# A change to a kernel

A Trainium2 kernel in raw Bass. Each change is traced through the code before it is run; then its result is given, and at the end why.

## The inputs

From the reference program:

~~~python
kernel_name = 'mk_early_fusion_embed_d2_tok_img1024_r4_03e2ab'
~~~

The reference program's inputs, by name, type and shape:

~~~text
x: float32 [16, 256, 256, 1]
x_txt: int32 [16, 32]
L0_tok_Wa: float32 [1024, 1]
L0_tok_ba: float32 [1]
L0_tok_Wd1: float32 [3072, 3]
L0_tok_bd1: float32 [3]
L0_tok_Wd2: float32 [12288, 3]
L0_tok_bd2: float32 [3]
L0_tok_Wd3: float32 [49152, 3]
L0_tok_bd3: float32 [3]
L0_txt_weight: float32 [50257, 256]
L0_txt_lora_A: float32 [50257, 8]
L0_txt_lora_B: float32 [8, 256]
L0_attn_Wq: float32 [256, 1024]
L0_attn_bq: float32 [1024]
L0_attn_Wk: float32 [256, 1024]
L0_attn_bk: float32 [1024]
L0_attn_Wv: float32 [256, 1024]
L0_attn_bv: float32 [1024]
L0_attn_Wo: float32 [1024, 256]
L0_attn_bo: float32 [256]
L0_ffn_g1: float32 [256]
L0_ffn_Wq: float32 [256, 256]
L0_ffn_Wdkv: float32 [256, 128]
L0_ffn_Wuk: float32 [128, 256]
L0_ffn_Wuv: float32 [128, 256]
L0_ffn_Wo: float32 [256, 256]
L0_ffn_g2: float32 [256]
L0_ffn_gate_w: float32 [256, 8]
L0_ffn_w1: float32 [8, 256, 512]
L0_ffn_w2: float32 [8, 512, 256]
L1_attn_U: float32 [256, 32]
L1_ffn_gate_w: float32 [256, 16]
L1_ffn_gate_b: float32 [16]
L1_ffn_ew1: float32 [16, 256, 512]
L1_ffn_ew3: float32 [16, 256, 512]
L1_ffn_ew2: float32 [16, 512, 256]
L1_ffn_sw1: float32 [2, 256, 512]
L1_ffn_sw3: float32 [2, 256, 512]
L1_ffn_sw2: float32 [2, 512, 256]
~~~

## The kernel

This version passes the check below. Parts that the changes do not touch are left out, as marked.

~~~python
from contextlib import ExitStack
import concourse.bass as bass
import numpy as np
from concourse import mybir
ALU = mybir.AluOpType
ACT = mybir.ActivationFunctionType
AX = mybir.AxisListType
F32 = mybir.dt.float32
F32R = mybir.dt.float32r
BF16 = mybir.dt.bfloat16
I32 = mybir.dt.int32
B, IMG, TXT, D = 16, 256, 32, 256
S = IMG + TXT
TR = 96
NJ = S // TR
NT = B * NJ
# ... lines 17 to 21 left out
class Tally:
    def __init__(self, sem, per, ahead=0):
        self.sem, self.per, self.ahead = sem, per, ahead
    def now(self, b, n):
        assert isinstance(b, int) or self.ahead + n > 0
        return b * self.per + (self.ahead + n)
    def before(self, b, n):
        assert self.ahead + n > self.per
        return b * self.per + (self.ahead + n - self.per)
def wait(eng, tally, b, n):
    if isinstance(b, int) and b * tally.per + tally.ahead + n <= 0:
        return
    eng.wait_ge(tally.sem, tally.now(b, n))
class Chain:
    def __init__(self, eng, sem):
        self.eng, self.sem, self.n = eng, sem, 0
# ... lines 38 to 41 left out
class LoopChain:
    def __init__(self, eng, sem, per, ahead=0):
        self.eng, self.tally, self.n = eng, Tally(sem, per, ahead), 0
    def start(self, b):
        self.b, self.n = b, 0
    def link(self, ins):
        ins.then_inc(self.tally.sem, 1)
        self.n += 1
        assert self.n <= self.tally.per
        self.eng.wait_ge(self.tally.sem, self.tally.now(self.b, self.n))
    def end(self):
        assert self.n == self.tally.per, self.n
def slot(b, j=None):
    return bass.ds(b * NJ, NJ) if j is None else bass.ds(b * NJ + j, 1)
# ... lines 56 to 69 left out
def stage_front(nc, A, keep, sem, sb, pb):
# ... lines 71 to 111 left out
    x_rows = A["x"].rearrange("b (i r) w o -> (b i) r (w o)", r=8)
    h0_img = h0.rearrange("(b s) d -> b s d", b=B)
    with nc.Block() as block:
        @block.sync
        def _(sp):
            for t in range(NI):
                sp.dma_start(xt[:, t], x_rows[t * 128:(t + 1) * 128]).then_inc(img_in[t], 16)
            for lv, name in enumerate(("L0_tok_Wd3", "L0_tok_Wd2", "L0_tok_Wd1")):
                src = A[name].rearrange("(c p q) k -> p c (q k)", c=3, p=32)
                for m in range(4):
                    sp.dma_start(w_band[lv][32 * m:32 * m + 32], src).then_inc(weights_in, 16)
            for m in range(4):
                sp.dma_start(w_app[32 * m:32 * m + 32], A["L0_tok_Wa"].rearrange("(p q) k -> p (q k)", p=32)).then_inc(weights_in, 16)
# ... lines 125 to 132 left out
        def _(act):
            act.dma_start(tok_id[:, :], A["x_txt"].rearrange("b s -> (b s)").rearrange("(q p) -> p q", p=128),
                          allow_slow_non_contiguous=True).then_inc(ids_in, 16)
            act.dma_start(lora_b[:, :], A["L0_txt_lora_B"]).then_inc(small_in, 16)
            for name, a, n in (("L0_tok_bd3", 0, 3), ("L0_tok_bd2", 3, 3), ("L0_tok_bd1", 6, 3), ("L0_tok_ba", 9, 1)):
                act.dma_start(bias[:, a:a + n], A[name].partition_broadcast(128)).then_inc(small_in, 16)
# ... lines 139 to 146 left out
        def _(pool):
# ... lines 148 to 159 left out
            for q in range(4):
                rows = bass.IndirectOffsetOnAxis(ap=tok_id[:, q:q + 1], axis=0)
                pool.indirect_dma_start(lora[:, q], None, A["L0_txt_lora_A"], rows).then_inc(lora_in, 16)
                pool.indirect_dma_start(text[:, q], None, A["L0_txt_weight"], rows).then_inc(text_in, 16)
# ... lines 164 to 181 left out
        def _(dve):
# ... lines 183 to 200 left out
            for t in range(NI):
                dve.wait_ge(img_in[t], 16)
                analysis(t)
                for lv in range(3):
                    for k in range(3):
# ... lines 206 to 210 left out
                        dve.sem_inc(dots_done, 1)
                ch.link(dve.tensor_tensor_reduce(scratch[:, 0:32], coarse[:, t], w_app[:, :], 0.125, 0.0,
                                                 ALU.mult, ALU.add, dots[:, t, 9:10]))
                dve.sem_inc(dots_done, 1)
# ... lines 215 to 228 left out
            dve.sem_inc(z_ready, 1)
# ... lines 230 to 257 left out
            for t in range(NI):
# ... lines 259 to 264 left out
                dve.sem_inc(rows_done, 1)
# ... lines 266 to 322 left out
        at = self.gw * (hd % self.pack)
# ... lines 324 to 435 left out
class Ring:
# ... lines 437 to 441 left out
    def claim(self, pe, b, u):
        v = u - len(self.banks)
        t, n = self.freed[v % len(self.freed)]
        wait(pe, t, b, n if v >= 0 else n - t.per)
# ... lines 446 to 450 left out
class Norm:
# ... lines 452 to 458 left out
    def dve_stats(self, dve, src, at):
# ... lines 460 to 462 left out
        dve.sem_inc(self.stats_seen, 1)
# ... lines 464 to 482 left out
def at_now(b):
    return lambda tally, n: tally.now(b, n)
def at_first(tally, n):
    return n
def at_second(tally, n):
    return tally.per + n
def at_turn(b):
    return lambda tally, n: tally.now(b, n)
def stage_attention(nc, A, keep, sem, sb, pb):
    h, ident = keep["h"], keep["ident"]
    NH, HD = 16, 64
    E = NH * HD
# ... lines 495 to 510 left out
    raw = sb("raw", [128, 2, E], F32)
# ... lines 512 to 550 left out
    raw_in = [sem(f"attn_raw_in{u}") for u in range(2)]
# ... lines 552 to 555 left out
    with nc.Block() as block:
        @block.sync
        def _(sp):
# ... lines 559 to 561 left out
            blocks = [rows_of(A["L0_attn_" + name])[:, k] for name, w, k, scale in raws]
            for i in range(2):
                sp.dma_start(raw[:, i], blocks[i]).then_inc(raw_in[i], 16)
            for t, name in ((bq, "bq"), (bk, "bk"), (bv, "bv")):
                sp.dma_start(t[:, :], column(A["L0_attn_" + name], 128), allow_slow_non_contiguous=True).then_inc(w_in, 16)
            sp.dma_start(wo[:, :, :], rows_of(A["L0_attn_Wo"])).then_inc(w_in, 16)
            sp.dma_start(bo[:, :], A["L0_attn_bo"].partition_broadcast(1)).then_inc(w_in, 16)
            for i in range(2, len(raws)):
                sp.wait_ge(raw_low, i - 1)
                sp.dma_start(raw[:, i % 2], blocks[i]).then_inc(raw_in[i % 2], 16)
# ... lines 572 to 590 left out
        def _(act):
            for i, (name, w, k, scale) in enumerate(raws):
                act.wait_ge(raw_in[i % 2], 16 * (i // 2 + 1))
                act.activation(w[:, 0, k], raw[:, i % 2], ACT.Copy, scale=scale).then_inc(raw_high, 1)
# ... lines 595 to 714 left out
        def _(dve):
            dve.wait_ge(h_in[0], 16)
            dve.sem_inc(h_done.sem, h_done.ahead)
# ... lines 718 to 738 left out
            for i, (name, w, k, scale) in enumerate(raws):
                dve.wait_ge(raw_high, i + 1)
                dve.scalar_tensor_tensor(out=w[:, 1, k], in0=raw[:, i % 2], scalar=scale, in1=w[:, 0, k].bitcast(F32),
# ... lines 742 to 771 left out
            next_tile = lambda b: lambda j: h[:, slot(b + 1, j)]
# ... lines 773 to 784 left out
def stage_latent(nc, A, keep, sem, sb, pb):
# ... lines 786 to 788 left out
    NE = 8
# ... lines 790 to 828 left out
        for n, at in (("q", q_at), ("k", k_at), ("v", v_at)):
# ... lines 830 to 838 left out
    c_done, q_done, k_done, v_done = (Tally(sem("l" + n), per) for n, per in
# ... lines 840 to 852 left out
    c_full, q_full, k_full, v_full = (Tally(sem("l" + n), per) for n, per in
# ... lines 854 to 870 left out
    with nc.Block() as block:
        @block.sync
        def _(sp):
            sp.dma_start(wq0[:, :, :], rows_of(A["L0_ffn_Wq"])).then_inc(w_in, 16)
            sp.dma_start(wdkv[:, :, :], rows_of(A["L0_ffn_Wdkv"])).then_inc(w_in, 16)
            sp.dma_start(wuk0[:, :], A["L0_ffn_Wuk"]).then_inc(w_in, 16)
            sp.dma_start(wuv0[:, :], A["L0_ffn_Wuv"]).then_inc(w_in, 16)
            sp.dma_start(gate[:, :, :], rows_of(A["L0_ffn_gate_w"])).then_inc(w_in, 16)
            sp.dma_start(g1[:, :], column(A["L0_ffn_g1"], 128), allow_slow_non_contiguous=True).then_inc(w_in, 16)
            sp.dma_start(g2[:, :], A["L0_ffn_g2"].partition_broadcast(TR)).then_inc(w_in, 16)
            sp.wait_ge(padded, 1)
            wo_rows = A["L0_ffn_Wo"].rearrange("(g i p) d -> i p g d", i=128 // HP, p=HD)
# ... lines 883 to 885 left out
        def _(pool):
# ... lines 887 to 899 left out
            with pool.Fori(0, B) as b:
# ... lines 901 to 903 left out
                pool.sem_inc(pool_seen, 1)
                pool.tensor_tensor(h[:, slot(b)], h[:, slot(b)], rows[:, slot(b)], ALU.add).then_inc(h_done.sem, 1)
                pool.wait_ge(h_done.sem, h_done.now(b, 1))
                pool.wait_ge(t_done.sem, t_done.now(b, NJ))
                pool.sem_inc(pool_seen, 1)
                pool.tensor_tensor(rows[:, slot(b)], t_rows[:, :, :], zero[:, :, :], ALU.add).then_inc(rows_done.sem, 1)
        @block.scalar
        def _(act):
            act.sem_inc(t_t_done.sem, t_t_done.ahead)
# ... lines 913 to 942 left out
            late = {9: lambda act, b: mean_squares(lambda j: rows[:, slot(b + 1, j)], mean_sq, at_turn(b), xn_done, sq_done),
                    R_AT: lambda act, b: copies("r", r_t, turned_r, r_t_done, at_turn(b), g1),
                    O_AT + 1: lambda act, b: mean_squares(lambda j: rows[:, slot(b, j)], mean_sq2, at_turn(b), x1_done, sq2_done),
# ... lines 946 to 949 left out
        def _(pe):
# ... lines 951 to 999 left out
            def result(pe, b):
# ... lines 1001 to 1047 left out
            late = {R_AT: lambda pe, b: turn(xr, xr_done, turned_r, "r", at_turn(b), b), C_AT: project_c, O_AT: result,
# ... lines 1049 to 1052 left out
        def _(dve):
            dve.sem_inc(x1_done.sem, x1_done.ahead)
            dve.sem_inc(logits_done.sem, logits_done.ahead)
# ... lines 1056 to 1088 left out
            def add(dve, b):
                for j in range(NJ):
                    dve.wait_ge(out_full.sem, out_full.now(b, j + 1))
                    to = rows[:, slot(b, j)]
                    dve.tensor_tensor(to, ring.bank(at_use("o", j))[0:TR, 0:D].unsqueeze(1), to, ALU.add).then_inc(x1_done.sem, 1)
            def routed_rows(dve, b):
                dve.wait_ge(rms2.done.sem, rms2.done.now(b, 1))
                for j in range(NJ):
                    dve.scalar_tensor_tensor(out=t_rows[:, j:j + 1], in0=rows[:, slot(b, j)], scalar=rms2.inv[:, j:j + 1],
                                             in1=g2[:, :].unsqueeze(1), op0=ALU.mult, op1=ALU.mult).then_inc(t_done.sem, 1)
            def logits_copy(dve, b):
                dve.wait_ge(gated.sem, gated.now(b, 1))
                dve.tensor_copy(logits[:, slot(b)], ring.bank(at_use("g", 0))[0:TR, 0:NJ * NE].rearrange("p (j e) -> p j e", e=NE))\
                   .then_inc(logits_done.sem, 1)
            next_tile = lambda b: lambda j: h[:, slot(b + 1, j)]
            next_row = lambda b: lambda j: rows[:, slot(b + 1, j)]
# ... lines 1105 to 1121 left out
class Routing:
    def __init__(self, sem, sb, pb, name, n_experts, slots):
# ... lines 1124 to 1139 left out
        self.slot = slots
# ... lines 1141 to 1145 left out
        self.mask_ready, self.counted = sem(name + "_mask_ready"), sem(name + "_counted")
# ... lines 1147 to 1158 left out
        for i, (src, to) in enumerate(((scores, self.first), (self.work[:, :, :], self.second))):
# ... lines 1160 to 1175 left out
    def dve_places(self, dve, ch):
        self.n_counts += 1
        dve.sem_inc(self.mask_ready, 1)
# ... lines 1179 to 1194 left out
        ch.link(dve.tensor_reduce(to, self.pick[:, :, :], AX.X, ALU.add))
class Experts:
    def __init__(self, nc, sem, sb, pb, name, tile_rows, turns, per_set, gated, fixed=False, n_raw=2, n_x=2):
        self.r, self.n, self.turns, self.per_set, self.gated, self.fixed = tile_rows, 3 * tile_rows, turns, per_set, gated, fixed
        self.ct = f = 2 * per_set
        self.n_x = n_x
        r, n = self.r, self.n
        self.x = sb(name + "_x", [r, n_x, 3, D], F32)
        self.x_t = sb(name + "_x_t", [128, 2, 2, KD, n], F32R)
        shapes = [[KD, 512], [KD, 512], [4, D]] if gated else [[KD, 512], [4, D]]
        self.pieces = range(len(shapes))
        sets = 1 if fixed else 2
        self.w = [sb(f"{name}_w{p}", [128, sets, 2, *shape], F32R) for p, shape in enumerate(shapes)]
        self.raw = [sb(f"{name}_raw{i}", [128, 1024], F32) for i in range(n_raw)]
        self.act = sb(name + "_act", [128, 2, n], F32)
        self.hid_a = sb(name + "_hid_a", [128, 2, 2, 2, n], F32R)
        self.hid_b = sb(name + "_hid_b", [128, 2, 2, n], F32R)
        self.y = sb(name + "_y", [r, 2, 3, D], F32) if not fixed else None
        self.p_x = [pb(f"{name}_p_x{k}", [128, BANK], F32) for k in range(2)]
        self.p_g = [pb(f"{name}_p_g{k}", [128, BANK], F32) for k in range(2)]
        self.p_u = [pb(f"{name}_p_u{k}", [128, BANK], F32) for k in range(2)] if gated else None
        self.p_y = [pb(f"{name}_p_y{k}", [128, BANK], F32) for k in range(2)]
        self.x_in = [Tally(sem(f"{name}_x_in{u}"), 16 * f // n_x) for u in range(n_x)]
# ... lines 1218 to 1224 stand in the diff
        self.up_full = Tally(sem(name + "_up_full"), 4 * f, 4 * f)
        self.act_done = Tally(sem(name + "_act_done"), 4 * f, 4)
        self.prod_done = Tally(sem(name + "_prod_done"), 4 * f, 4)
        self.hid_high = Tally(sem(name + "_hid_high"), 4 * f, 4)
        self.hid_low = Tally(sem(name + "_hid_low"), 4 * f, 4)
        self.y_full = Tally(sem(name + "_y_full"), 3 * f, 3 * f)
        self.y_done = Tally(sem(name + "_y_done"), 3 * f, 3)
    def pe_ahead(self, pe):
        for t in (self.y_full, self.turned, self.up_full):
            pe.sem_inc(t.sem, t.ahead)
    def act_ahead(self, act):
        act.sem_inc(self.act_done.sem, self.act_done.ahead)
        act.sem_inc(self.hid_high.sem, self.hid_high.ahead)
    def dve_ahead(self, dve):
        for t in (self.y_done, self.x_low, self.hid_low, *self.w_low):
            dve.sem_inc(t.sem, t.ahead)
        if self.gated:
            dve.sem_inc(self.prod_done.sem, self.prod_done.ahead)
    def sp_ahead(self, sp):
        for t in self.y_out:
            sp.sem_inc(t.sem, t.ahead)
    def laps(self, eng, lap):
        with eng.Fori(0, self.turns - 1) as b:
            for i in range(self.ct):
                lap(b, i, True, True)
        for i in range(self.ct):
            lap(self.turns - 1, i, i + 1 < self.ct, i + 2 < self.ct)
    def prepared(self, b, i):
        if self.fixed:
            return ()
        last = isinstance(b, int) and b == self.turns - 1
        if self.per_set == 1:
            parts = [(i + 2, 0), (i + 1, 1)]
        else:
            parts = [(i // 2 + 1, p) for p in ((0, 1) if i % 2 == 0 else (2,))]
        return [(s, p) for s, p in parts if not (last and s >= 2)]
    def w_set(self, i):
        return 0 if self.fixed else i // self.per_set
    def w_slot(self, s, p, part):
        return self.w[p][:, s % 2, part].rearrange("p a n -> p (a n)")
    def raw_of(self, s, p):
        return self.raw[(len(self.pieces) * s + p) % len(self.raw)][:, :]
    def w_high_part(self, act, b, s, p):
        act.wait_ge(self.raw_in[p].sem, self.raw_in[p].now(b, 16 * (s + 1)))
        if p == self.pieces[-1]:
            act.wait_ge(self.y_full.sem, self.y_full.now(b, 3 * self.per_set * (s - 1)))
        else:
            act.wait_ge(self.up_full.sem, self.up_full.now(b, 4 * self.per_set * (s - 1)))
        split_high(act, self.w_slot(s, p, 0), self.raw_of(s, p)).then_inc(self.w_high[p].sem, 1)
    def w_low_part(self, dve, b, s, p):
        dve.wait_ge(self.w_high[p].sem, self.w_high[p].now(b, s + 1))
        split_low(dve, self.w_slot(s, p, 1), self.raw_of(s, p), self.w_slot(s, p, 0)).then_inc(self.w_low[p].sem, 1)
    def raw_free(self, eng, b, s, p):
        before = len(self.pieces) * s + p - len(self.raw)
        s0, p0 = divmod(before, len(self.pieces))
        eng.wait_ge(self.w_low[p0].sem, self.w_low[p0].now(b, s0 + 1))
    def hid(self, i, part, c):
        return self.hid_a[:, i % 2, part, c] if c < 2 else self.hid_b[:, part, c - 2]
    def hid_free(self, eng, b, i, c):
        eng.wait_ge(self.y_full.sem, self.y_full.now(b, 3 * (i - 1 if c < 2 else i)))
    def x_load(self, sp, b, i, src):
        sp.wait_ge(self.turned.sem, self.turned.now(b, i - self.n_x + 1))
        sp.dma_start(self.x[:, i % self.n_x], src).then_inc(self.x_in[i % self.n_x].sem, 16)
    def pe_turn(self, pe, b, i, ident):
        u = i % self.n_x
        pe.wait_ge(self.x_in[u].sem, self.x_in[u].now(b, 16 * (i // self.n_x + 1)))
        pe.wait_ge(self.x_low.sem, self.x_low.now(b, 2 * i))
        for k in range(KD):
# ... lines 1293 to 1304 left out
    def pe_up(self, pe, b, i, c):
        s = self.w_set(i)
        if c == 0:
            pe.wait_ge(self.x_low.sem, self.x_low.now(b, 2 * (i + 1)))
            for p in self.pieces[:-1]:
                pe.wait_ge(self.w_low[p].sem, self.w_low[p].now(0 if self.fixed else b, s + 1))
# ... lines 1311 to 1314 left out
        for p, to in ((0, self.p_g), (1, self.p_u)) if self.gated else ((0, self.p_g),):
# ... lines 1316 to 1347 left out
    def pe_down(self, pe, b, i, j):
        s, w = self.w_set(i), self.w[-1]
        n = 3 * i + j
        if j == 0:
            t = self.w_low[self.pieces[-1]]
            pe.wait_ge(t.sem, t.now(0 if self.fixed else b, s + 1))
        pe.wait_ge(self.y_done.sem, self.y_done.now(b, n - 1))
        at = slice(self.r * j, self.r * (j + 1))
# ... lines 1356 to 1361 left out
    def dve_out(self, dve, b, i, j):
# ... lines 1363 to 1367 left out
        dve.tensor_copy(self.y[:, i % 2, j], self.p_y[n % 2][0:self.r, 0:D]).then_inc(self.y_done.sem, 1)
    def dve_add(self, dve, b, i, j, to, factor):
        n = 3 * i + j
        dve.wait_ge(self.y_full.sem, self.y_full.now(b, n + 1))
        dve.scalar_tensor_tensor(out=to, in0=self.p_y[n % 2][0:self.r, 0:D].unsqueeze(1), scalar=factor, in1=to,
                                 op0=ALU.mult, op1=ALU.add).then_inc(self.y_done.sem, 1)
    def y_store(self, eng, b, i, dst):
        eng.wait_ge(self.y_done.sem, self.y_done.now(b, 3 * i + 3))
# ... lines 1376 to 1404 left out
                    self.dve_up(dve, b, i, c, low)
    def act_program(self, act):
        self.act_ahead(act)
        for p in self.pieces[:-1]:
            self.w_high_part(act, 0, 0, p)
        self.act_x(act, 0, 0)
        self.w_high_part(act, 0, 0, self.pieces[-1])
        self.act_pair(act, 0, 0, 0)
        self.act_up(act, 0, 0, 2)
        self.act_x(act, 0, 1)
        self.act_up(act, 0, 0, 3)
        self.act_hid(act, 0, 0, 2)
        self.act_hid(act, 0, 0, 3)
        if not self.fixed and self.per_set == 1:
            self.w_high_part(act, 0, 1, 0)
        def lap(b, i, up, turn):
            if up:
                self.act_pair(act, b, i + 1, 0)
            for s, p in self.prepared(b, i):
                self.w_high_part(act, b, s, p)
            if turn:
                self.act_x(act, b, i + 2)
# ... lines 1427 to 1433 stand in the diff
        self.dve_x(dve, 0, 0)
        self.w_low_part(dve, 0, 0, self.pieces[-1])
        self.dve_pair(dve, 0, 0, 0)
        if self.gated:
            self.dve_up(dve, 0, 0, 2, False)
        self.dve_x(dve, 0, 1)
        if self.gated:
            self.dve_up(dve, 0, 0, 3, False)
        self.dve_up(dve, 0, 0, 2)
        self.dve_up(dve, 0, 0, 3)
        if not self.fixed and self.per_set == 1:
            self.w_low_part(dve, 0, 1, 0)
        def lap(b, i, up, turn):
            w = [*self.prepared(b, i), None, None]
            if up:
                self.dve_pair(dve, b, i + 1, 0)
            for j in range(2):
                out(b, i, j)
                if w[j]:
                    self.w_low_part(dve, b, *w[j])
            if turn:
                self.dve_x(dve, b, i + 2)
# ... lines 1456 to 1461 stand in the diff
            self.sp_ahead(sp)
        for i in range(2):
            self.x_load(sp, 0, i, x_of(0, i))
        def lap(b, i, up, turn):
            k = i + 2
            if not (isinstance(b, int) and k >= self.ct):
                self.x_load(sp, b, k, x_of(b, k))
            store(b, i)
        self.laps(sp, lap)
SLOTS0 = 32 * 384
SLOTS1 = 16 * 720
def chunk_rows(dram, b, per_turn, i, r):
    return dram[bass.ds(b * (per_turn * 3 * r) + i * 3 * r, 3 * r)].rearrange("(j p) d -> p j d", p=r)
def pool_scatter(pool, slots, rows, dram, limit, done, done_slots):
    if done_slots:
        pool.wait_ge(done_slots[0], done_slots[1])
    for t in range(NT):
        for i in range(2):
            pool.indirect_dma_start(dram, bass.IndirectOffsetOnAxis(ap=slots[:, i, t:t + 1], axis=0), rows[:, t], None,
                                    bounds_check=limit, oob_is_err=False).then_inc(done, 16)
    pool.wait_ge(done, 16 * 2 * NT)
class Combine:
    def __init__(self, sem, sb, name, slots, weight, ahead):
        self.g = sb(name + "_g", [TR, 2, NJ, D], F32)
        self.slots, self.weight = slots, weight
        self.here = Tally(sem(name + "_here"), 16 * 2 * NJ, 16 * 2 * NJ * ahead)
        self.added = Tally(sem(name + "_added"), 2 * NJ, 2 * NJ * ahead)
    def pool_gather(self, pool, batch, ys, count):
        if count:
            pool.wait_ge(self.added.sem, 2 * NJ * count)
        for i in range(2):
            for j in range(NJ):
                t = NJ * batch + j
                pool.indirect_dma_start(self.g[:, i, j], None, ys, bass.IndirectOffsetOnAxis(ap=self.slots[:, i, t:t + 1], axis=0))\
                    .then_inc(self.here.sem, 16)
    def dve_add(self, dve, at, h, weight):
        dve.wait_ge(self.here.sem, at(self.here, 16 * 2 * NJ))
        for i in range(2):
            if i:
                dve.wait_ge(self.added.sem, at(self.added, NJ))
            for j in range(NJ):
                dve.scalar_tensor_tensor(out=h(j), in0=self.g[:, i, j:j + 1], scalar=weight(i, j), in1=h(j),
                                         op0=ALU.mult, op1=ALU.add).then_inc(self.added.sem, 1)
        dve.wait_ge(self.added.sem, at(self.added, 2 * NJ))
def stage_experts0(nc, A, keep, sem, sb, pb):
    rows, ident, logits = keep["rows"], keep["ident"], keep["logits0"]
    NE, R = 8, 128
    N = 3 * R
    NC = SLOTS0 // N
    MOST = NTOK // N
    assert NC == 2 * NTOK // N + NE
    slots, weight = keep["slots0"], keep["weight0"]
    w_row = sb("w_row", [128, NC + 2], I32)
    w_row_now = sb("w_row_now", [128, 2], I32)
    xs, ys = keep["xs"], keep["ys"]
    rdve, rseen, iotas = sem("rt0_dve"), sem("rt0_seen"), sem("rt0_iotas")
    gap, gap_exp = sem("gap"), sem("gap_exp")
    slots_done, scattered = sem("slots0_done"), sem("scattered0")
    with ExitStack() as inner:
# ... lines 1521 to 1528 left out
        chunk_id = sb1("chunk_id", [128, NC + 2], F32)
        passed = sb1("passed", [128, NC + 2, NE], F32)
        of_chunk = sb1("of_chunk", [128, NC + 2], F32)
        part_id = sb1("part_id", [128, 1], F32)
        with nc.Block() as block:
            @block.gpsimd
            def _(pool):
                rt.pool_consts(pool, rseen)
                pool.iota(bound[:, :], pattern=[[N, MOST]], base=0, channel_multiplier=0,
                          allow_small_or_imprecise_dtypes=True).then_inc(iotas, 1)
                pool.iota(chunk_id[:, :], pattern=[[1, NC + 2]], base=0, channel_multiplier=0,
# ... lines 1540 to 1542 left out
                pool_scatter(pool, rt.slot, rows, xs, SLOTS0 - 1, scattered, (slots_done, 1))
            @block.scalar
            def _(act):
                act.wait_ge(gap, 1)
                act.activation(weight[:, 1, 0:NT], weight[:, 1, 0:NT], ACT.Exp).then_inc(gap_exp, 1)
# ... lines 1548 to 1551 left out
            def _(dve):
                ch = Chain(dve, rdve)
                ch.link(dve.memset(weight[:, :, NT:], 0.0))
# ... lines 1555 to 1557 left out
                ch.link(dve.tensor_tensor(weight[:, 1, 0:NT], rt.top[:, 1], rt.top[:, 0], ALU.subtract))
                dve.sem_inc(gap, 1)
                ch.link(dve.tensor_tensor(rt.mask[:, :, :], rt.first[:, :, :], rt.second[:, :, :], ALU.add))
                rt.dve_places(dve, ch)
                ch.link(dve.tensor_tensor(filled[:, :, :], rt.until[:, NT - 1].unsqueeze(2).to_broadcast([128, NE, MOST]),
                                          bound[:, :].unsqueeze(1).to_broadcast([128, NE, MOST]), ALU.is_gt))
                ch.link(dve.tensor_reduce(n_chunks[:, :], filled[:, :, :], AX.X, ALU.add))
                ch.link(dve.tensor_tensor_scan(chunks_until[:, :], rt.ones[:, 0:NE], n_chunks[:, :], 0.0, ALU.mult, ALU.add))
                ch.link(dve.tensor_tensor(start[:, :], chunks_until[:, :], n_chunks[:, :], ALU.subtract))
                ch.link(dve.tensor_scalar(start[:, :], start[:, :], float(N), None, ALU.mult))
                ch.link(dve.tensor_tensor(rt.place[:, :, :], rt.place[:, :, :],
                                          start[0:TR].unsqueeze(1).to_broadcast([TR, NT, NE]), ALU.add))
                for i, chosen in enumerate((rt.first, rt.second)):
                    rt.dve_take(dve, ch, rt.place[:, :, :], chosen, rt.slot_f[:, i])
                dve.tensor_copy(rt.slot[:, :, :], rt.slot_f[:, :, :]).then_inc(slots_done, 1)
                ch.link(dve.tensor_tensor(passed[:, :, :], chunk_id[:, :].unsqueeze(2).to_broadcast([128, NC + 2, NE]),
                                          chunks_until[:, :].unsqueeze(1).to_broadcast([128, NC + 2, NE]), ALU.is_ge))
                ch.link(dve.tensor_reduce(of_chunk[:, :], passed[:, :, :], AX.X, ALU.add))
                ch.link(dve.tensor_scalar(of_chunk[:, :], of_chunk[:, :], float(NE - 1), 128.0, ALU.min, ALU.mult))
                ch.link(dve.tensor_scalar(w_row[:, :], of_chunk[:, :], part_id[:, 0:1], None, ALU.add))
                dve.wait_ge(gap_exp, 1)
                ch.link(dve.tensor_scalar(weight[:, 0, 0:NT], weight[:, 1, 0:NT], 1.0, None, ALU.add))
                ch.link(dve.reciprocal(weight[:, 0, 0:NT], weight[:, 0, 0:NT]))
                ch.link(dve.tensor_tensor(weight[:, 1, 0:NT], weight[:, 1, 0:NT], weight[:, 0, 0:NT], ALU.mult))
# ... lines 1582 to 1588 stand in the diff
            @block.sync
            def _(sp):
                ex.sp_program(sp, lambda b, i: chunk_rows(xs, b, 2, i, R),
                              lambda b, i: ex.y_store(sp, b, i, chunk_rows(ys, b, 2, i, R)))
                for u in range(2):
                    sp.wait_ge(ex.y_out[u].sem, ex.y_out[u].now(ex.turns, 0))
            @block.gpsimd
            def _(pool):
                def load(b, s):
                    pool.tensor_copy(w_row_now[:, s:s + 1], w_row[:, bass.ds(b * 2 + s, 1)]).then_inc(row_copied.sem, 1)
                    pool.wait_ge(row_copied.sem, row_copied.now(b, s + 1))
# ... lines 1600 to 1606 stand in the diff
                    for s in range(2):
                        load(b, s)
                for p in ex.pieces:
                    pool.wait_ge(ex.raw_in[p].sem, ex.raw_in[p].now(ex.turns, 0))
            @block.scalar
            def _(act):
                ex.act_program(act)
            @block.tensor
            def _(pe):
                ex.pe_program(pe, ident)
            @block.vector
            def _(dve):
                ex.dve_program(dve, lambda b, i, j: ex.dve_out(dve, b, i, j))
def stage_distance(nc, A, keep, sem, sb, pb):
    h, rows, ident, logits = keep["h"], keep["rows"], keep["ident"], keep["logits1"]
    R, NE = 32, 16
    u3 = sb("u3", [128, KD, 3, R], F32)
    gate = sb("gate1", [128, KD, NE], F32)
    minus_half = sb("minus_half5", [TR, NJ], F32)
    eps = sb("ln_eps5", [TR, NJ], F32)
    zero = sb("zero5", [TR, NJ, D], F32)
    xn = sb("dxn", [TR, NJ, D], F32)
    xc = sb("dxc", [TR, NJ, D], F32)
    x_t = sb("dx_t", [128, KD, S], F32)
    c_t = sb("dc_t", [128, KD, S], F32)
    q_t = sb("dq_t", [3 * R, S], F32)
    k_t = sb("dk_t", [3 * R, S], F32)
    prob = sb("dprob", [TR, NJ, S], F32)
    prob_t = sb("dprob_t", [TR, NJ, S], F32)
# ... lines 1636 to 1641 left out
    cb = Combine(sem, sb, "cb0", keep["slots0"], keep["weight0"], ahead=2)
# ... lines 1643 to 1648 left out
    y_full, y_done = Tally(sem("dy_full"), 1, 1), Tally(sem("dy_done"), 4, 4)
# ... lines 1650 to 1655 left out
    with nc.Block() as block:
        @block.sync
        def _(sp):
            for i in range(3):
                sp.dma_start(u3[:, :, i], rows_of(A["L1_attn_U"])).then_inc(w_in, 16)
            sp.dma_start(gate[:, :, :], rows_of(A["L1_ffn_gate_w"])).then_inc(w_in, 16)
        @block.gpsimd
        def _(pool):
# ... lines 1664 to 1667 left out
            pool.sem_inc(kept_c.sem, kept_c.ahead)
            def keep_rows(src, src_done, to, done, at):
                pool.wait_ge(src_done.sem, at(src_done, NJ))
                pool.sem_inc(pool_seen, 1)
                pool.tensor_tensor(to, src[:, :, :], zero[:, :, :], ALU.add).then_inc(done.sem, 1)
            cb.pool_gather(pool, 0, keep["ys"], 0)
            for b, at in ((0, at_first), (1, at_second)):
                norm.pool_inverse(pool, eps, minus_half, at)
                keep_rows(xn, xn_done, rows[:, slot(b)], kept_x, at)
                cb.pool_gather(pool, b + 1, keep["ys"], b + 1)
            for b in range(B):
# ... lines 1679 to 1681 left out
                if b + 2 < B:
                    cb.pool_gather(pool, min(b + 3, B - 1), keep["ys"], b + 3)
                if b + 1 < B:
                    keep_rows(xn, xn_done, rows[:, slot(b + 2)], kept_x, at_now(b))
                keep_rows(xc, xc_done, rows[:, slot(b)], kept_c, at_now(b))
        @block.scalar
        def _(act):
            act.sem_inc(c_t_done.sem, c_t_done.ahead)
            act.sem_inc(logits_done.sem, logits_done.ahead)
            def project(at):
# ... lines 1692 to 1695 left out
                act.activation(q_t[0:R, :], p_x[0][0:R, 0:S], ACT.Copy, scale=2.0).then_inc(y_done.sem, 1)
                act.activation(k_t[0:R, :], p_x[0][0:R, 0:S], ACT.Copy).then_inc(y_done.sem, 1)
                act.activation(q_t[R:2 * R, :], p_x[0][R:2 * R, 0:S], ACT.Square).then_inc(y_done.sem, 1)
                act.activation(k_t[2 * R:3 * R, :], p_x[0][2 * R:3 * R, 0:S], ACT.Square).then_inc(y_done.sem, 1)
# ... lines 1700 to 1711 left out
            def apply_and_route(b, last=False):
# ... lines 1713 to 1721 left out
                act.activation(logits[:, slot(b)], p_x[1][0:TR, S:S + NJ * NE].rearrange("p (j e) -> p j e", e=NE), ACT.Copy)\
# ... lines 1723 to 1727 left out
        def _(pe):
            pe.sem_inc(turned_c.sem, turned_c.ahead)
            pe.sem_inc(weighted.sem, weighted.ahead)
# ... lines 1731 to 1736 left out
            def project(at):
                pe.wait_ge(x_t_done.sem, at(x_t_done, KD))
                for k in range(KD):
                    mm = pe.matmul(p_x[0][0:3 * R, 0:S], u3[:, k], x_t[:, k], start=k == 0, stop=k == KD - 1)
                mm.then_inc(y_full.sem, 1)
            def scores(at):
                pe.wait_ge(y_done.sem, at(y_done, 4))
# ... lines 1744 to 1754 left out
            def weigh(b, j):
                for kt in range(NJ):
                    mm = pe.matmul(p_t[j][:, 0:D].unsqueeze(1), prob_t[:, kt, TR * j:TR * j + TR], rows[:, slot(b, kt)],
# ... lines 1758 to 1763 left out
            def apply_and_route(b, last=False):
# ... lines 1765 to 1769 left out
                if not last:
                    turn(xn, xn_done, turned_x, lambda tally, n: tally.before(b, n))
# ... lines 1772 to 1790 left out
        def _(dve):
# ... lines 1792 to 1796 left out
            dve.memset(q_t[2 * R:3 * R, :], -1.0).then_inc(consts, 1)
            dve.memset(k_t[R:2 * R, :], -1.0).then_inc(consts, 1)
            def stats_x(b, at):
                cb.dve_add(dve, at, lambda j: h[:, slot(b, j)], lambda i, j: cb.weight[:, i, slot(b, j)])
                dve.sem_inc(norm.stats_seen, 1)
                norm.dve_stats(dve, lambda j: h[:, slot(b, j)], at)
            def apply_x(b, at):
                norm.dve_apply(dve, lambda j: h[:, slot(b, j)], lambda j: xn[:, j:j + 1], at, xn_done)
# ... lines 1805 to 1811 left out
            def apply_and_route(b, last=False):
# ... lines 1813 to 1815 left out
                for j in range(NJ):
# ... lines 1817 to 1819 left out
                    to = h[:, slot(b, j)]
# ... lines 1821 to 1825 left out
                dve.sem_inc(norm_c.stats_seen, 1)
                norm_c.dve_stats(dve, lambda j: h[:, slot(b, j)], at_now(b))
                if not last:
                    dve.wait_ge(turned_x.sem, turned_x.now(b, 1))
                    dve.wait_ge(kept_x.sem, kept_x.before(b, 1))
                    apply_x(b + 2, at_now(b))
                dve.wait_ge(turned_c.sem, turned_c.before(b, 1))
                dve.wait_ge(kept_c.sem, kept_c.before(b, 1))
                norm_c.dve_apply(dve, lambda j: h[:, slot(b, j)], lambda j: xc[:, j:j + 1], at_now(b), xc_done)
            with dve.Fori(0, B - 1) as b:
                apply_and_route(b)
            apply_and_route(B - 1, last=True)
CAP = 720
LOWEST = -3.4028234663852886e38
def shared_expert(nc, A, keep, sem, e, pool_work, slots=None, weight=None):
    h, rows, ident = keep["h"], keep["rows"], keep["ident"]
    with ExitStack() as inner:
        sb = lambda name, shape, dt: inner.enter_context(nc.sbuf_tensor(name, shape, dt))
        pb = lambda name, shape, dt: inner.enter_context(nc.psum_tensor(name, shape, dt))
        ex = Experts(nc, sem, sb, pb, f"sh{e}", TR, B // 2, 1, True, fixed=True, n_raw=3)
        cb = Combine(sem, sb, "cb1", slots, weight, 0) if slots is not None else None
        out_stored = sem(f"out_stored{e}")
        out = keep["out"].rearrange("b (j p) d -> p (b j) d", p=TR)
        with nc.Block() as block:
            @block.sync
            def _(sp):
                for p, name in enumerate(("sw1", "sw3", "sw2")):
                    sp.dma_start(ex.raw_of(0, p), A["L1_ffn_" + name][e].rearrange("p k n -> p (k n)")).then_inc(ex.raw_in[p].sem, 16)
                def store(b, i):
                    if cb:
                        sp.wait_ge(cb.added.sem, b * (4 * NJ) + 2 * NJ * (i + 1))
                        sp.dma_start(out[:, slot(b * 2 + i)], h[:, slot(b * 2 + i)]).then_inc(out_stored, 16)
                ex.sp_program(sp, lambda b, i: rows[:, slot(b * 2 + i)], store)
                if cb:
                    sp.wait_ge(out_stored, 16 * B)
            @block.gpsimd
            def _(pool):
                if cb:
                    for b in range(B):
                        cb.pool_gather(pool, b, keep["ys"][0:SLOTS1], b)
                else:
                    pool_work(pool)
            @block.scalar
            def _(act):
                ex.act_program(act)
            @block.tensor
            def _(pe):
                ex.pe_program(pe, ident)
            @block.vector
# ... lines 1875 to 1885 stand in the diff
    NE, R = 16, 120
    N = 3 * R
    assert NE * CAP == SLOTS1 and CAP % N == 0
    shape = [TR, NT, NE]
    slots = sb("slots1", [TR, 2, NT], I32)
    weight = sb("weight1", [TR, 2, NT], F32)
    gather_slot = sb("gather_slot", [TR, 2, NT], I32)
    route_sem = [sem(n) for n in ("rt1_dve", "rt1_seen", "rt1_in", "shifted", "exp1_done", "slots1_done", "scattered1")]
    rdve, rseen, b_in, shifted, exp_done, slots_done, scattered = route_sem
    steps = 31
    with ExitStack() as inner:
        sb2 = lambda name, shape, dt: inner.enter_context(nc.sbuf_tensor(name, shape, dt))
        pb2 = lambda name, shape, dt: inner.enter_context(nc.psum_tensor(name, shape, dt))
        rt = Routing(sem, sb2, pb2, "rt1", NE, slots)
        gate_b = sb2("gate_b", [TR, NE], F32)
        score = sb2("score", shape, F32)
        token_max = sb2("token_max", [TR, NT], F32)
        own = sb2("own", shape, F32)
        above = sb2("above", shape, F32)
        equal = sb2("equal", shape, F32)
        count = sb2("count", [TR, NE], F32)
        limit = sb2("limit", [TR, NE], I32)
        trial = sb2("trial", [TR, NE], I32)
        raised = sb2("raised", [TR, NE], I32)
        bit_f = sb2("bit_f", [TR, NE], F32)
        tried_f = sb2("tried_f", [TR, NE], F32)
        bit = sb2("bit", [TR, NE], I32)
        n_above = sb2("n_above", [TR, NE], F32)
        expert_slot = sb2("expert_slot", [TR, NE], F32)
        p_count = pb2("p_count", [TR, BANK], F32)
# ... lines 1916 to 1918 left out
        with nc.Block() as block:
            @block.sync
            def _(sp):
                sp.dma_start(gate_b[:, :], A["L1_ffn_gate_b"].partition_broadcast(TR)).then_inc(b_in, 16)
            @block.gpsimd
            def _(pool):
                rt.pool_consts(pool, rseen)
# ... lines 1926 to 1943 left out
            def _(dve):
# ... lines 1945 to 1950 left out
                dve.sem_inc(shifted, 1)
# ... lines 1952 to 1974 left out
                with dve.Fori(0, steps) as b:
# ... lines 1976 to 1986 left out
                    search.end()
# ... lines 1988 to 2007 left out
                for i, chosen in enumerate((rt.first, rt.second)):
                    rt.dve_take(dve, ch, rt.place[:, :, :], chosen, rt.slot_f[:, i])
                    rt.dve_take(dve, ch, above[:, :, :], chosen, weight[:, i])
                ch.link(dve.tensor_copy(rt.slot[:, :, :], rt.slot_f[:, :, :]))
                ch.link(dve.tensor_scalar(gather_slot[:, :, :], rt.slot_f[:, :, :], float(SLOTS1 - 1), None, ALU.min))
    shared_expert(nc, A, keep, sem, 0, lambda pool: pool_scatter(pool, slots, rows, xs, SLOTS1 - 1, scattered, None))
    with ExitStack() as inner:
        sb2 = lambda name, shape, dt: inner.enter_context(nc.sbuf_tensor(name, shape, dt))
        pb2 = lambda name, shape, dt: inner.enter_context(nc.psum_tensor(name, shape, dt))
        ex = Experts(nc, sem, sb2, pb2, "ex1", R, NE // 2, CAP // N, True, n_x=1)
        with nc.Block() as block:
            @block.sync
            def _(sp):
                ex.sp_program(sp, lambda b, i: chunk_rows(xs, b, 4, i, R),
                              lambda b, i: ex.y_store(sp, b, i, chunk_rows(ys, b, 4, i, R)))
                for u in range(2):
                    sp.wait_ge(ex.y_out[u].sem, ex.y_out[u].now(ex.turns, 0))
            @block.gpsimd
            def _(pool):
                with pool.Fori(0, ex.turns) as b:
                    for s in range(2):
                        for p, name in enumerate(("ew1", "ew3", "ew2")):
                            ex.raw_free(pool, b, s, p)
                            pool.sem_inc(rseen, 1)
                            pool.dma_start(ex.raw_of(s, p).unsqueeze(1),
                                           A["L1_ffn_" + name][bass.ds(b * 2 + s, 1)].rearrange("e p k n -> p e (k n)"))\
                                .then_inc(ex.raw_in[p].sem, 16)
                for p in ex.pieces:
                    pool.wait_ge(ex.raw_in[p].sem, ex.raw_in[p].now(ex.turns, 0))
            @block.scalar
            def _(act):
                ex.act_program(act)
            @block.tensor
            def _(pe):
                ex.pe_program(pe, ident)
            @block.vector
            def _(dve):
                ex.dve_program(dve, lambda b, i, j: ex.dve_out(dve, b, i, j))
    shared_expert(nc, A, keep, sem, 1, None, gather_slot, weight)
STAGES = (stage_front, stage_attention, stage_latent, stage_experts0, stage_distance, stage_experts1)
def build(nc, A, out):
    with ExitStack() as whole:
        def sem(name):
            return whole.enter_context(nc.semaphore(name))
        def big(name):
            return whole.enter_context(nc.sbuf_tensor(name, [TR, NT + NJ, D], F32))
        keep = {
            "ident": whole.enter_context(nc.sbuf_tensor("ident", [128, 128], F32)),
            "logits0": whole.enter_context(nc.sbuf_tensor("logits0", [TR, NT + NJ, 8], F32)),
            "logits1": whole.enter_context(nc.sbuf_tensor("logits1", [TR, NT + NJ, 16], F32)),
            "slots0": whole.enter_context(nc.sbuf_tensor("slots0", [TR, 2, NT], I32)),
            "weight0": whole.enter_context(nc.sbuf_tensor("weight0", [TR, 2, NT + NJ], F32)),
            "ident_done": sem("ident_done"),
            "h0": nc.dram_tensor("h0", [NTOK, D], F32).ap(),
            "xs": nc.dram_tensor("xs", [SLOTS0 + 512, D], F32).ap(),
            "ys": nc.dram_tensor("ys", [SLOTS0, D], F32).ap(),
            "out": out,
        }
        for stage in STAGES:
# ... lines 2067 to 2070 left out
            with ExitStack() as here:
# ... lines 2072 to 2076 left out
                pb = lambda name, shape, dt: here.enter_context(nc.psum_tensor(name, shape, dt))
                stage(nc, A, keep, stage_sem, sb, pb)
# ... lines 2079 to 2090 left out
def kernel(**inputs):
# ... lines 2092 to 2094 left out
    arrays, A = {}, {}
    for name in _INS:
# ... lines 2097 to 2099 left out
        A[name] = nc.dram_tensor(f"in_{name}", a.shape, mybir.dt.from_np(a.dtype), kind="ExternalInput").ap()
    out = nc.dram_tensor("out_h", (B, S, D), F32, kind="ExternalOutput").ap()
    build(nc, A, out)
    return run_bass_kernel_spmd(nc, [arrays], core_ids=[0]).results[0]["out_h"]
~~~

## The check

Each version is built for the chip and then run in the instruction-level simulator with its race detector on. The run must end, and the outputs must be finite and agree with the reference within bounds. A version can fail by a data race, a semaphore race, a deadlock, NaN or inf, wrong values, a read of memory that it has not written, or a refusal by the build. The simulator fills memory that was never written with NaN and refuses most reads of bytes that still belong to an earlier tile.

## Change 1, to the kernel above

~~~diff
--- before.py
+++ after.py
@@ -1218,7 +1218,7 @@
         self.y_out = [Tally(sem(f"{name}_y_out{u}"), 16 * f // 2, 1) for u in range(2)]
         self.raw_in = [Tally(sem(f"{name}_raw_in{p}"), 32) for p in self.pieces]
         self.w_high = [Tally(sem(f"{name}_w_high{p}"), 2) for p in self.pieces]
-        self.w_low = [Tally(sem(f"{name}_w_low{p}"), 2, 1) for p in self.pieces]
+        self.w_low = [Tally(sem(f"{name}_w_low{p}"), 2, 2) for p in self.pieces]
         self.turned = Tally(sem(name + "_turned"), f, 2)
         self.x_high = Tally(sem(name + "_x_high"), 2 * f)
         self.x_low = Tally(sem(name + "_x_low"), 2 * f, 2)
@@ -1427,7 +1427,7 @@
             if up:
                 self.act_pair(act, b, i + 1, 2)
         self.laps(act, lap)
-    def dve_program(self, dve, out):
+    def dve_program(self, dve, out, end=None):
         self.dve_ahead(dve)
         for p in self.pieces[:-1]:
             self.w_low_part(dve, 0, 0, p)
@@ -1456,6 +1456,8 @@
             out(b, i, 2)
             if up:
                 self.dve_pair(dve, b, i + 1, 2)
+            if end:
+                end(b, i)
         self.laps(dve, lap)
     def sp_program(self, sp, x_of, store):
         if not self.fixed:
@@ -1582,7 +1584,7 @@
     with ExitStack() as inner:
         sb2 = lambda name, shape, dt: inner.enter_context(nc.sbuf_tensor(name, shape, dt))
         pb2 = lambda name, shape, dt: inner.enter_context(nc.psum_tensor(name, shape, dt))
-        ex = Experts(nc, sem, sb2, pb2, "ex0", R, NC // 2, 1, False)
+        ex = Experts(nc, sem, sb2, pb2, "ex0", R, NC // 2, 1, False, n_raw=4)
         row_copied = Tally(sem("row_copied"), 2)
         weights = [A[name].rearrange("e p k n -> (e p) (k n)") for name in ("L0_ffn_w1", "L0_ffn_w2")]
         with nc.Block() as block:
@@ -1600,7 +1602,7 @@
                     for p in ex.pieces:
                         ex.raw_free(pool, b, s, p)
                         pool.sem_inc(rseen, 1)
-                        pool.indirect_dma_start(ex.raw[p][:, :], None, weights[p],
+                        pool.indirect_dma_start(ex.raw_of(s, p), None, weights[p],
                                                 bass.IndirectOffsetOnAxis(ap=w_row_now[:, s:s + 1], axis=0))\
                             .then_inc(ex.raw_in[p].sem, 16)
                 with pool.Fori(0, ex.turns) as b:
@@ -1875,11 +1877,11 @@
             def _(dve):
                 def result(b, i, j):
                     ex.dve_add(dve, b, i, j, h[:, slot(b * 2 + i, j)], 0.5)
-                    if cb and j == NJ - 1:
-                        dve.wait_ge(ex.y_done.sem, ex.y_done.now(b, 3 * i + 3))
-                        at = lambda tally, n: b * (2 * tally.per) + (tally.per * i + n)
-                        cb.dve_add(dve, at, lambda j: h[:, slot(b * 2 + i, j)], lambda c, j: weight[:, c, slot(b * 2 + i, j)])
-                ex.dve_program(dve, result)
+                def routed(b, i):
+                    dve.wait_ge(ex.y_done.sem, ex.y_done.now(b, 3 * i + 3))
+                    at = lambda tally, n: b * (2 * tally.per) + (tally.per * i + n)
+                    cb.dve_add(dve, at, lambda j: h[:, slot(b * 2 + i, j)], lambda c, j: weight[:, c, slot(b * 2 + i, j)])
+                ex.dve_program(dve, result, routed if cb else None)
 def stage_experts1(nc, A, keep, sem, sb, pb):
     rows, ident, logits = keep["rows"], keep["ident"], keep["logits1"]
     xs, ys = keep["xs"], keep["ys"]
~~~

### Trace

1. The diff, hunk by hunk:
   - `w_low` changes `ahead` from 1 to 2. This touches every `Experts` instance (ex0, ex1, sh0, sh1).
   - `dve_program` gains `end=None`.
   - Its `lap` calls `end(b, i)` after the last `dve_pair`.
   - ex0 gets `n_raw=4`, adding two [128, 1024] F32 buffers.
   - The ex0 weight gather writes `ex.raw_of(s, p)` in place of `ex.raw[p]`. It touches `raw_in[p]`, `w_low[p]` and `w_row_now`.
   - In `shared_expert`, the routed add moves from `result` at j == 2 into `routed`, passed as `end` when `cb` exists.

2. Is the new `ahead` consistent? `dve_ahead` increments each `w_low` by `t.ahead`, now 2. Readers go through `now`, which adds the same 2.
   - sh: `now(0, 1)` = 3, and the semaphore holds 2 + 1 = 3 after its only split.
   - ex1 (3 pieces, 2 raws), s=0, p=0: before = -2, divmod gives (-1, 1), and the wait is `now(b, 0)` = 2b+2. That is the 2 ahead plus 2b splits from the earlier turns, so the previous user of that buffer is done.
   - ex1, s=0, p=2: before = 0, and the wait on `w_low[0]` is 2b+3, i.e. after split (b, 0) of piece 0, which used raw0.

   The constant holds everywhere.

3. Does `raw_free` protect the bytes in ex0 with 2 pieces and 4 raws?
   - s=0, p=0: before = -4, s0 = -2, n = -1. The assert needs 2 - 1 > 0, which holds. The wait is 2b+1.
   - s=0, p=1: before = -3, divmod (-2, 1), wait 2b+1.
   - s=1: s0 = -1, wait 2b+2.

   Buffers are raw0/raw1 for set 0 and raw2/raw3 for set 1. For global set g = 2b+s the earlier user is g-2, whose split brings `w_low[p]` to 2 + (g-1) = 2b+s+1, exactly the wait. At b=0 this gives 1 and 2, at b=7 15 and 16, at b=15 31 and 32. The split waited on `w_high`, so ACT's read is over too. The raw bytes are guarded by `eng.wait_ge(self.w_low[p0].sem, ...)`.

4. Do the readers name the same buffer? `prepared` gives (2,0),(1,1) at i=0 and (3,0),(2,1) at i=1. `raw_of`: 4%4=0, 3, 6%4=2, 5%4=1. These are the buffers into which the next turn's s=0 and s=1 load. Names agree.

5. Space in ex0, bytes per partition.
   - Experts: x 6144, x_t 12288, w0 16384, w1 16384, raw 16384, act 3072, hid_a 12288, hid_b 6144, y 6144. Sum 95232.
   - Kept: h and rows at 52224 each, ident 512, logits 1632 + 3264, slots0 384, weight0 408, w_row and w_row_now 144. Sum 110792.
   - Total 206024 against about 212,800. About 6.6 KiB remains on the printed lines.

6. How many gathers can be in flight on one `raw_in[p]`? The semaphore is per piece, not per buffer: `Tally(sem(f"{name}_raw_in{p}"), 32) for p in self.pieces`.
   - Before, with two raws, load (0,1) of piece p waited for the split of (0,0). That split followed `w_high`, which followed `raw_in[p] >= 16`. One transfer per semaphore was open.
   - Now, at b=0: load (0,0) waits `w_low >= 1` and load (0,1) waits `w_low >= 2`. DVE's opening `sem_inc` of 2 meets both with no split done. Pool issues `raw_of(0,0)` on `raw_in[0]`, `raw_of(0,1)` on `raw_in[1]`, then `raw_of(1,0)` on `raw_in[0]` and `raw_of(1,1)` on `raw_in[1]`. Between the pairs stand only a small copy, its wait on `row_copied`, the `w_low` waits already met, and `rseen` increments. Nothing waits for the first gathers.

7. Who waits in the middle? ACT: `act.wait_ge(self.raw_in[p].sem, self.raw_in[p].now(b, 16 * (s + 1)))`, i.e. 16 at b=0, s=0, then `split_high` reads raw0. The gathers of sets 0 and 1 together bring 32. The Trainium skill's DMA page says that a transfer's 16 increments come from engines finishing independently, and that with two in flight on one semaphore a partial target may be filled by the later one's early completions. So 16 can be, say, 13 from set 0 and 3 from set 1, with part of raw0 still unwritten. Being on one Pool queue does not put the increments of the two gathers in order.

8. Does a later trip close it? At b=7, load (7,0) needs `w_low[p] >= 15`, i.e. 13 splits, through set 12. Load (7,1) needs 16, through set 13. Set 14's arrival is not required before set 15's issue, so two stay possible in flight. The drain wait after the loop asks for the total and would be sound; the per-set waits are not. The finding stands on every trip.

9. A second place: `w_row_now[:, s:s + 1]`. Copy (1,0) overwrites column 0 right after the b=0 gathers are issued. Previously the waits of load (0,1) proved that the gathers of (0,0) had landed; now nothing does. If the offsets count as read during the transfer, this is a data race as well. When the offsets are consumed, the Trainium skill does not say, so this ranks below step 7.

10. The moved routed add. `routed(b, i)` waits `y_done.now(b, 3 * i + 3)`, which the three `dve_add`s of this tile meet (`out(b, i, 2)` comes earlier in the same lap). It writes `h` slot 2b+i, and `dve_pair` for i+1 does not depend on it. Pool's next gather waits on `added`, and the sync store waits `4*NJ*b + 2*NJ*(i+1)`; both counts are unchanged. The last lap also calls `end`. For sh0, `end` is None. The values and their order of addition to `h` are the same, so this move closes cleanly.

11. Weighing: buffers, counts and space agree, and no cycle appears because the extra credits only loosen waits. The fault met first is the wait on `raw_in[p]` at 16, which increments of two unordered gathers can meet, already at b=0. The possible `w_row_now` overwrite comes second. The race detector is expected to report the semaphore race.

Verdict before the run: it fails with a semaphore race (chance of passing: 9 in 100).

### Result

The version failed with a data race.

~~~text
RaceCondition: Single-core race (core 0)
WRITE(w_row_now) without proper synchronization with prior op READ(w_row_now) that updates ex0_raw_in1 to 16, but this WRITE only waited on ex0_raw_in1 >= 0 since its last clear or decrement (165 increments before that are not counted).
Prior Instruction I-6037 :  PL DMACopy out=[dt.float32@ex0_raw1_set:[[1024, 128], [1, 1024]]] in=[dt.float32@in_L0_ffn_w2_set:[[1024, 1024], [1, 1024]], dt.int32@w_row_now_set:[[2, 128], [1, 1]], R[Pool_last_index_6035]] queue=qPoolDynamic mode=Copy oob_is_err=True cce_op=AluOpType.bypass single_packet=False ant_dge_precooked=False  update:S[ex0_raw_in1]+=16
Current Instruction I-6018 :  PL TensorCopy out=[dt.int32@w_row_now_set:[[2, 128], [1, 1]]] in=[dt.int32@w_row_set:R[Pool_tmp_6023][[34, 128], [1, 1]]]  update:S[row_copied]++1
~~~

## Trying a fix

Step 9 found this fault: I-6037 is the piece-1 gather of load (0,0), which reads column 0 of `w_row_now` and brings ex0_raw_in1 to 16. I-6018 is the copy of load (1,0), ordered only after ex0_raw_in1 >= 0. The repair also closes the shared counts of steps 6 to 8.

~~~diff
--- before.py
+++ after.py
@@ -1609,4 +1609,7 @@
                     for s in range(2):
                         load(b, s)
+                        for p in ex.pieces:
+                            pool.wait_ge(ex.raw_in[p].sem, ex.raw_in[p].now(b, 16 * (s + 1)))
+                        pool.sem_inc(rseen, 1)
                 for p in ex.pieces:
                     pool.wait_ge(ex.raw_in[p].sem, ex.raw_in[p].now(ex.turns, 0))
~~~

Pool now sees both gathers of a set land before the next copy or gather. Each `raw_in` wait of ACT then has its 16 increments complete before a later gather adds any. The four buffers still admit a set before the previous one is split. The counts 32b+16 and 32b+32 need no consumer progress, so no cycle appears and no space is added. The remaining risks are the extra `rseen` increments and a second fault hidden in the moved routed add. Chance of passing: 87 in 100.

The patched version passed the check.

The run confirms that the reported pair is ordered and that no further race, deadlock or wrong value shows; the patched version was not run on a chip. The patch cures the fault, since after each `load(b, s)` Pool waits until both of its gathers have landed, before it reaches the next copy. It gives up the overlap between the gathers of neighbouring sets, but keeps the gather ahead of the split. The added `sem_inc(rseen, 1)` was not tested alone.

## Why change 1 failed

The message gives the deciding rule: an offset read counts until a wait proves the gather's completion, directly or through a later event that implies it. In the kernel before the change, with two raws, `raw_free` of load (0,1) waited for both splits of set 0, which implied that both gathers of that set had landed.

Whether a chip would be harmed by this pair is unclear, since the `row_copied` wait of load (0,1) lies between gather and overwrite.

The trace in hindsight. Step 9 found the very pair, then placed it below step 7. It was left unchecked that the checker holds the operand until the DMA's increment, and step 11 repeated the ranking, so the verdict named a semaphore race where the run reported a data race. The printed order favoured the data race: after issuing set 1's gathers, Pool reaches `pool.tensor_copy(w_row_now...)` with no wait on arrival, whereas ACT's wait on `raw_in` can only pass after increments arrive.

Steps 3 and 6 hold. Step 7's fault, two gathers in flight on one `raw_in[p]`, stands by the Trainium skill's DMA page and would endanger a chip, though the run stopped before reporting it. The patched version lacks it: Pool's own wait on `raw_in[p]` puts every later increment after the 16 that ACT's wait counts, so none of them can fill that count.

To carry over. When buffers or credits are added so that a load no longer waits for the previous one, list every operand the DMA reads, such as an offset column, and find a wait before its next overwrite that proves the DMA's completion, directly or through what followed it. Check the shared completion semaphore for a second transfer in flight as well.
